# A change to a kernel

A Trainium2 kernel in Tile for eight cores. Each change is traced through the code before it is run; then its result is given, and at the end why.

## The inputs

From the reference program:

~~~python
kernel_name = 'mk_seq_postln_d1_jaxref_r2_eff1e5'
_drawn_inputs = setup_float32
def setup_float32(seed: int=0):
    np.random.seed(seed)
    _w = jnp.asarray
    def _L0_attn_setup():
        import jax, jax.numpy as jnp
        import numpy as np
        import math
        NUM_RFS = 512
        DIM = 512
        OUT_DIM = 512
        B, S = (4, 1024)
        def _rfs(xw, ab, AB, gs):
            dot_products = jnp.einsum('...d,rd->...r', xw, ab[:, None] * gs)
            correction = (0.5 * jnp.sum(xw * xw, axis=-1))[..., None] * (ab * ab)
            return 1.0 / math.sqrt(NUM_RFS) * AB * jnp.exp(dot_products - correction)
        key = jax.random.key(0)
        k1, k2, k3, k4 = jax.random.split(key, 4)
        x = jax.random.normal(k1, (B, S, DIM), dtype=jnp.float32) * 0.03
        input_weights = jax.random.normal(k2, (OUT_DIM, DIM), dtype=jnp.float32) * 0.03
        xis = jax.random.uniform(k3, (NUM_RFS,), dtype=jnp.float32) * 0.5
        proj_matrix = jax.random.normal(k4, (NUM_RFS, DIM), dtype=jnp.float32)
        return {'x': x, 'input_weights': input_weights, 'xis': xis, 'proj_matrix': proj_matrix}
    _L0_attn_in = _L0_attn_setup()
    def _L0_ffn_setup():
        import jax, jax.numpy as jnp
        import numpy as np
        INPUT_SIZE = 512
        OUTPUT_SIZE = 512
        key = jax.random.key(0)
        kx, kt, kp, ktn, kpn = jax.random.split(key, 5)
        x = jax.random.normal(kx, (8, 1024, INPUT_SIZE), dtype=jnp.float32)
        theta = jax.random.normal(kt, (INPUT_SIZE, OUTPUT_SIZE), dtype=jnp.float32) * 0.02
        phi = jax.random.normal(kp, (INPUT_SIZE, OUTPUT_SIZE), dtype=jnp.float32) * 0.02
        theta_noise = jax.random.normal(ktn, (INPUT_SIZE, OUTPUT_SIZE), dtype=jnp.float32) * 0.01
        phi_noise = jax.random.normal(kpn, (INPUT_SIZE, OUTPUT_SIZE), dtype=jnp.float32) * 0.01
        return {'x': x, 'theta': theta, 'phi': phi, 'theta_noise': theta_noise, 'phi_noise': phi_noise}
    _L0_ffn_in = _L0_ffn_setup()
    _d = {'L0_attn_x': _L0_attn_in['x'], 'L0_attn_input_weights': _L0_attn_in['input_weights'], 'L0_attn_xis': _L0_attn_in['xis'], 'L0_attn_proj_matrix': _L0_attn_in['proj_matrix'], 'L0_ffn_theta': _L0_ffn_in['theta'], 'L0_ffn_phi': _L0_ffn_in['phi'], 'L0_ffn_theta_noise': _L0_ffn_in['theta_noise'], 'L0_ffn_phi_noise': _L0_ffn_in['phi_noise']}
    _x0 = _d['L0_attn_x']
    _d['L0_attn_x'] = jax.random.normal(jax.random.fold_in(jax.random.key(0), 1), (4, 2048, 512), dtype=_x0.dtype)
    del _x0
    return _d
def setup_float32(seed=0):
    import zlib
    import numpy as np
    out = dict(_drawn_inputs(seed))
    spreads = {}
    factors = {'L0_ffn_theta': 8.0, 'L0_ffn_theta_noise': 8.0}
    for name, (base, spread) in spreads.items():
        noise = np.random.default_rng([zlib.crc32(name.encode()), seed]).standard_normal(out[name].shape)
        drawn = base * np.exp(spread * noise) if base else spread * noise
        out[name] = jnp.asarray(drawn.astype(out[name].dtype))
    for name, factor in factors.items():
        out[name] = (out[name] * factor).astype(out[name].dtype)
    return out
def setup_inputs():
    return {k: jnp.asarray(v).astype(jnp.bfloat16) for k, v in setup_float32(0).items()}
~~~

## The kernel

This version passes the check below.

~~~python
import math
from concourse import bass, mybir
from concourse.libnrt import PhysicalAddress, get_dma_mask_from_physical, logical_to_physical_core_id
ALL = ("core_a", "core_b", "hbm")
ACT = mybir.ActivationFunctionType
ALU = mybir.AluOpType
BF16 = mybir.dt.bfloat16
F32 = mybir.dt.float32
NARMS = 128
NEAR = (1, 2, 3)
FAR = (4, 5, 6, 7)
def input_shard_spec():
    return {
        "L0_attn_x": (("core_a", "core_b"), "hbm", None),
        "L0_attn_input_weights": (ALL, None),
        "L0_ffn_theta": (None, ALL),
        "L0_ffn_phi": (None, ALL),
        "L0_ffn_theta_noise": (None, ALL),
        "L0_ffn_phi_noise": (None, ALL),
    }
def kernel(tc, ins, outs):
    nc = tc.nc
    x = ins["L0_attn_x"]
    w = ins["L0_attn_input_weights"]
    xis = ins["L0_attn_xis"]
    g = ins["L0_attn_proj_matrix"]
    out = outs[0]
    out_v = out[:, :, :].rearrange("b (h p j) d -> p (b h) j d", h=2, p=128, j=8)
    groups = [list(range(8))]
    PI = math.pi
    NJ = 8
    EPS = 1e-5
    with (
        tc.sbuf_pool(name="const", bufs=1) as cp,
        tc.sbuf_pool(name="work", bufs=3) as wp,
        tc.psum_pool(name="ps", bufs=2) as pp,
    ):
        xs = cp.tile([128, NJ, 512], BF16, name="xs")
        xv = x[0, :, :].rearrange("(p j) d -> p j d", j=NJ)
        gs = cp.tile([128, 4, 512], BF16, name="gs")
        ws = cp.tile([64, 512], BF16, name="ws")
        tp = cp.tile([128, 2, 2, 4, 64], BF16, name="tp")
        abc = cp.tile([128, 4], BF16, name="abc")
        abr = cp.tile([128, 512], BF16, name="abr")
        tpn = ["theta", "theta_noise", "phi", "phi_noise"]
        def load_tp(eng, i):
            eng.dma_start(out=tp[:, i // 2, i % 2], in_=ins["L0_ffn_" + tpn[i]][:, :].rearrange("(k p) o -> p k o", p=128))
        nc.sync.dma_start(out=gs[:], in_=g[:, :].rearrange("(t p) d -> p t d", p=128))
        nc.scalar.dma_start(out=xs[:, 0:4], in_=xv[:, 0:4])
        nc.sync.dma_start(out=ws[:], in_=w[:, :])
        nc.sync.dma_start(out=abr[:], in_=xis[None, :].to_broadcast([128, 512]))
        nc.sync.dma_start(out=abc[:], in_=xis[:].rearrange("(t p) -> p t", p=128))
        load_tp(nc.gpsimd, 0)
        load_tp(nc.gpsimd, 1)
        load_tp(nc.scalar, 2)
        load_tp(nc.scalar, 3)
        nc.sync.dma_start(out=xs[:, 4:8], in_=xv[:, 4:8])
        warm = cp.tile([128, 512], BF16, name="warm")
        ident = cp.tile([128, 128], BF16, name="ident")
        mean1 = cp.tile([128, 128], F32, name="mean1")
        nega = cp.tile([128, 512], BF16, name="nega")
        ab = cp.tile([128, 4], F32, name="ab")
        bia = cp.tile([128, 4], F32, name="bia")
        gT = cp.tile([128, 4, 512], BF16, name="gT")
        wT = cp.tile([128, 4, 64], BF16, name="wT")
        xT = cp.tile([128, 4, 1024], BF16, name="xT")
        x4 = cp.tile([128, 4, 1024], BF16, name="x4")
        x2 = cp.tile([128, 2, 1024], BF16, name="x2")
        xsq = cp.tile([128, 1024], BF16, name="xsq")
        w4 = cp.tile([128, 4, 64], BF16, name="w4")
        w2 = cp.tile([128, 2, 64], BF16, name="w2")
        wsq = cp.tile([128, 64], BF16, name="wsq")
        ang = cp.tile([128, 2, 256], F32, name="ang")
        rnd = cp.tile([128, 2, 256], F32, name="rnd")
        trig = cp.tile([128, 2, 4, 64], F32, name="trig")
        cs_mine = cp.tile([128, 2, 4, 64], BF16, name="cs_mine")
        w_mine = cp.tile([128, 4, 64], BF16, name="w_mine")
        w_all = cp.tile([128, 4, 8, 64], BF16, name="w_all")
        cs_all = cp.tile([128, 8, 8, 64], BF16, name="cs_all")
        recv = cp.tile([128, 7, NJ, 512], BF16, name="recv")
        fT = cp.tile([128, 4, 1024], BF16, name="fT")
        yT = cp.tile([128, 4, 1024], BF16, name="yT")
        res = cp.tile([128, NJ, 512], BF16, name="res")
        blk = lambda b: slice(b * 512, (b + 1) * 512)
        c128 = lambda k: slice(k * 128, (k + 1) * 128)
        MAGIC = 12582912.0
        def transpose_x(j, tag, square):
            pt = pp.tile([128, 4, 128], BF16, name="pt", tag=tag)
            for k in range(4):
                nc.tensor.transpose(pt[:, k], xs[:, j, c128(k)], ident[:])
            nc.vector.tensor_copy(xT[:, :, c128(j)], pt[:])
            if square:
                nc.scalar.activation(x4[:, :, c128(j)], pt[:], ACT.Square)
        def sumsq_x(b):
            sl = blk(b)
            nc.vector.tensor_tensor(x2[:, :, sl], x4[:, 0:2, sl], x4[:, 2:4, sl], ALU.add)
            nc.vector.tensor_tensor(xsq[:, sl], x2[:, 0, sl], x2[:, 1, sl], ALU.add)
        def feat_main(ps, b, t):
            for k in range(4):
                nc.tensor.matmul(ps, gT[:, k, c128(t)], xT[:, k, blk(b)], start=(k == 0), stop=False)
        def feat_corr(ps, b, t):
            nc.tensor.matmul(ps, nega[:, c128(t)], xsq[:, blk(b)], start=False, stop=True)
        def feat_exp(ps, b, t):
            nc.scalar.activation(fT[:, t, blk(b)], ps, ACT.Exp, bias=bia[:, t : t + 1], scale=ab[:, t : t + 1])
        def stage2(b, o):
            ps = pp.tile([128, 512], F32, name="ps2", tag="mm")
            for t in range(4):
                nc.tensor.matmul(
                    ps[:], w_all[:, t, 2 * o : 2 * o + 2, :].rearrange("p a f -> p (a f)"), fT[:, t, blk(b)],
                    start=(t == 0), stop=(t == 3),
                )
            return ps
        def stage2_add(ps, b, o):
            nc.vector.tensor_tensor(yT[:, o, blk(b)], ps[:], xT[:, o, blk(b)], ALU.add)
        class Tile3:
            def __init__(self, j, halves):
                self.j, self.halves, self.n = j, halves, 512 // halves
            def alloc(self):
                self.ri = pp.tile([128, 2, 512], F32, name="ri", tag="ri")
                self.yp = pp.tile([128, 512], F32, name="yp", tag="yp")
                self.sq = wp.tile([128, 2, 512], BF16, name="sq")
                self.s = wp.tile([128, 512], BF16, name="s")
                self.h = wp.tile([128, 512], BF16, name="h")
                self.u = wp.tile([128, 512], BF16, name="u")
                self.yj = wp.tile([128, 512], BF16, name="yj")
                self.acc = wp.tile([128, 4], F32, name="acc")
                self.st = wp.tile([128, 2, 6], F32, name="st")
                self.mv = wp.tile([128, 2], F32, name="mv")
                self.sm = wp.tile([128, 4], F32, name="sm")
                self.rr = wp.tile([128, 1], F32, name="rr")
            def cl(self, hf):
                return slice(hf * self.n, (hf + 1) * self.n)
            def mm(self, hf):
                cl = self.cl(hf)
                for k in range(4):
                    lhs = yT[:, k, c128(self.j)]
                    if hf == 0:
                        nc.tensor.matmul(self.yp[:, c128(k)], lhs, ident[:], start=True, stop=True)
                    for i in range(2):
                        rhs = cs_all[:, 4 * i + k].rearrange("p r o -> p (r o)")[:, cl]
                        nc.tensor.matmul(self.ri[:, i, cl], lhs, rhs, start=(k == 0), stop=(k == 3))
            def square(self, hf):
                cl = self.cl(hf)
                nc.scalar.activation(self.sq[:, :, cl], self.ri[:, :, cl], ACT.Square)
            def add(self, hf):
                cl = self.cl(hf)
                nc.vector.tensor_tensor(self.s[:, cl], self.sq[:, 0, cl], self.sq[:, 1, cl], ALU.add)
            def sqrt(self, hf):
                cl = self.cl(hf)
                nc.scalar.activation(self.h[:, cl], self.s[:, cl], ACT.Sqrt, accum_out=self.acc[:, hf : hf + 1])
            def ysq(self):
                nc.scalar.activation(self.yj[:], self.yp[:], ACT.Square, accum_out=self.acc[:, 2:3])
            def resid(self, hf):
                cl = self.cl(hf)
                nc.vector.tensor_tensor(self.u[:, cl], self.h[:, cl], self.yp[:, cl], ALU.add)
                nc.vector.bn_stats(self.st[:, hf], self.u[:, cl])
            def stats(self):
                acc, sm, mv, halves = self.acc, self.sm, self.mv, self.halves
                if halves == 2:
                    nc.vector.tensor_tensor(acc[:, 0:1], acc[:, 0:1], acc[:, 1:2], ALU.add)
                nc.vector.bn_aggr(mv[:], self.st[:, 0:halves].rearrange("p a f -> p (a f)"))
                nc.vector.scalar_tensor_tensor(sm[:, 0:1], acc[:, 0:1], -1.0 / 512, mv[:, 0:1], ALU.mult, ALU.add)
                nc.vector.tensor_tensor(sm[:, 1:2], sm[:, 0:1], sm[:, 0:1], ALU.mult)
                nc.vector.scalar_tensor_tensor(
                    sm[:, 2:3], acc[:, 2:3], 1.0 / 512, sm[:, 1:2], ALU.mult, ALU.subtract
                )
                nc.vector.tensor_scalar(sm[:, 2:3], sm[:, 2:3], EPS, EPS, ALU.add, ALU.mult)
            def sd(self):
                nc.scalar.activation(self.sm[:, 3:4], self.mv[:, 1:2], ACT.Sqrt, bias=self.sm[:, 2:3])
            def norm(self):
                nc.vector.reciprocal(self.rr[:], self.sm[:, 3:4])
                nc.vector.tensor_scalar(
                    res[:, self.j], self.u[:], self.mv[:, 0:1], self.rr[:], ALU.subtract, ALU.mult
                )
        with (
            tc.manual_schedule(engines={mybir.EngineType.PE, mybir.EngineType.DVE, mybir.EngineType.Activation}),
            tc.collective(
                replica_groups=groups, shared_outs=[w_all[:], cs_all[:], recv[:]], sems=2 + 2 * NJ
            ) as cc,
        ):
            nc.vector.memset(warm[:], 1.0)
            nc.gpsimd.affine_select(
                out=ident[:], in_=warm[:, :128], pattern=[[-1, 128]], compare_op=ALU.is_equal, fill=0.0, base=0,
                channel_multiplier=1,
            )
            nc.vector.memset(mean1[:], 1.0 / 512)
            pwm = pp.tile([128, 512], F32, name="pwm", tag="mm")
            for i in range(8):
                nc.tensor.matmul(pwm[:], warm[:, :128], warm[:], start=True, stop=True)
            for k in range(4):
                pt = pp.tile([128, 4, 128], BF16, name="pt", tag="mm" if k % 2 else "yp")
                for t in range(4):
                    nc.tensor.transpose(pt[:, t], gs[:, t, c128(k)], ident[:])
                nc.vector.tensor_copy(gT[:, k], pt[:].rearrange("p t r -> p (t r)"))
            for j in range(4):
                transpose_x(j, "mm" if j % 2 else "yp", True)
            ptw = pp.tile([128, 4, 64], BF16, name="ptw", tag="mm")
            for k in range(4):
                nc.tensor.transpose(ptw[:, k], ws[:, c128(k)], ident[:64, :64])
            nc.vector.tensor_copy(wT[:], ptw[:])
            nc.vector.tensor_tensor(w4[:], wT[:], wT[:], ALU.mult)
            nc.vector.tensor_tensor(w2[:], w4[:, 0:2], w4[:, 2:4], ALU.add)
            nc.vector.tensor_tensor(wsq[:], w2[:, 0], w2[:, 1], ALU.add)
            nc.vector.tensor_scalar(nega[:], abr[:], -0.5, None, ALU.mult)
            nc.vector.tensor_copy(ab[:], abc[:])
            nc.vector.tensor_scalar(bia[:], ab[:], -0.5 * math.log(512.0), None, ALU.add)
            sumsq_x(0)
            tpv = tp[:].rearrange("p a b k o -> p a b (k o)")
            nc.vector.scalar_tensor_tensor(ang[:, 0], tpv[:, 0, 0], PI / 2, tpv[:, 0, 1], ALU.add, ALU.add)
            nc.vector.tensor_tensor(ang[:, 1], tpv[:, 1, 0], tpv[:, 1, 1], ALU.add)
            nc.vector.tensor_scalar(ang[:], ang[:], 1.0 / (2 * PI), None, ALU.mult)
            nc.vector.tensor_scalar(rnd[:], ang[:], MAGIC, MAGIC, ALU.add, ALU.subtract)
            nc.vector.tensor_tensor(ang[:], ang[:], rnd[:], ALU.subtract)
            p0 = []
            for t in range(4):
                if t % 2 == 0:
                    pr = pp.tile([128, 2, 512], F32, name="pr", tag="ri")
                p0.append(pr[:, t % 2])
                feat_main(p0[t], 0, t)
                if t == 0:
                    pw = pp.tile([128, 4, 64], F32, name="pw", tag="mm")
                    for tt in range(4):
                        for k in range(4):
                            nc.tensor.matmul(pw[:, tt], gT[:, k, c128(tt)], wT[:, k], start=(k == 0), stop=False)
                        nc.tensor.matmul(pw[:, tt], nega[:, c128(tt)], wsq[:], start=False, stop=True)
                    for tt in range(4):
                        nc.scalar.activation(
                            w_mine[:, tt], pw[:, tt], ACT.Exp, bias=bia[:, tt : tt + 1], scale=ab[:, tt : tt + 1]
                        )
                    iw = cc.remote_dma_broadcast_einops(
                        w_all[:], w_mine[:], remote_sem=cc.sems[0], repeat="R p t f -> S p t R f"
                    )
            nc.scalar.activation(
                trig[:].rearrange("p a k o -> p (a k o)"), ang[:].rearrange("p a f -> p (a f)"), ACT.Sin, scale=6.283185
            )
            for t in range(4):
                feat_corr(p0[t], 0, t)
                feat_exp(p0[t], 0, t)
            for j in range(4, 8):
                transpose_x(j, "yp", False)
            nc.vector.tensor_tensor(x4[:, :, blk(1)], xT[:, :, blk(1)], xT[:, :, blk(1)], ALU.mult)
            sumsq_x(1)
            p1 = []
            for t in range(2):
                p1.append(pp.tile([128, 512], F32, name="ps1", tag="yp")[:])
                feat_main(p1[t], 1, t)
                if t == 0:
                    pm = pp.tile([128, 2, 64], F32, name="pm", tag="mm")
                    for k in range(4):
                        nc.tensor.matmul(pm[:], mean1[:], trig[:, :, k, :], start=(k == 0), stop=(k == 3))
                    nc.vector.tensor_tensor(
                        cs_mine[:], trig[:], pm[:].unsqueeze(2).to_broadcast([128, 2, 4, 64]), ALU.subtract
                    )
                    ic = cc.remote_dma_broadcast_einops(
                        cs_all[:], cs_mine[:].rearrange("p a k o -> p (a k) o"), remote_sem=cc.sems[1],
                        repeat="R p t f -> S p t R f",
                    )
                    cc.wait_inc(cc.sems[0], iw, acquire=[w_all[:]])
                    cc.wait_inc(cc.sems[1], ic, acquire=[cs_all[:]])
            for t in range(2):
                feat_corr(p1[t], 1, t)
                feat_exp(p1[t], 1, t)
            for o in range(4):
                stage2_add(stage2(0, o), 0, o)
            pr = pp.tile([128, 2, 512], F32, name="pr", tag="ri")
            for t in range(2, 4):
                feat_main(pr[:, t % 2], 1, t)
                feat_corr(pr[:, t % 2], 1, t)
                feat_exp(pr[:, t % 2], 1, t)
            T = [Tile3(j, 2 if j == NJ - 1 else 1) for j in range(NJ)]
            plan = {0: [0], 1: [1], 2: [2, 3]}
            for j in range(NJ):
                t = T[j]
                t.alloc()
                for hf in range(t.halves):
                    t.mm(hf)
                    t.square(hf)
                    if hf == 0 and j:
                        T[j - 1].sd()
                    t.add(hf)
                    t.sqrt(hf)
                    if hf == 0:
                        t.ysq()
                    if hf == 0 and j:
                        T[j - 1].norm()
                    if hf == 0:
                        for o in plan.get(j, []):
                            stage2_add(stage2(1, o), 1, o)
                    t.resid(hf)
                t.stats()
            T[-1].sd()
            T[-1].norm()
            for arm in tc.SwitchCoreId([mybir.EngineType.Pool, mybir.EngineType.SP], n=NARMS):
                rank = arm.logical % 8
                base = arm.logical - rank
                phys = lambda r: logical_to_physical_core_id(base + r, arm.node_id_4 & 1, trn_type="TRN2")
                pa0 = PhysicalAddress.from_phys(phys(0))
                if rank == 0:
                    cc.wait_entry_barrier(synchronizes=[recv[:]])
                    for j in range(NJ):
                        for q, rs in enumerate((NEAR, FAR)):
                            total = sum(bin(get_dma_mask_from_physical(phys(r), phys(0))).count("1") for r in rs)
                            cc.wait_inc(cc.sems[2 + 2 * j + q], total, acquire=[recv[:, rs[0] - 1 : rs[-1], j]])
                    for j in range(NJ):
                        nc.sync.dma_start(out=out_v[:, 0, j], in_=res[:, j])
                        for rs in (NEAR, FAR):
                            nc.sync.dma_start(
                                out=out_v[:, rs[0] : rs[-1] + 1, j], in_=recv[:, rs[0] - 1 : rs[-1], j]
                            )
                else:
                    mask = get_dma_mask_from_physical(arm.pa.phys, phys(0))
                    for j in range(NJ):
                        cc.remote_dma(
                            recv[:, rank - 1, j], res[:, j], remote_sem=cc.sems[2 + 2 * j + (rank >= FAR[0])],
                            pid=pa0.pnc, routing_id=pa0.rid, dma_engine_mask=mask,
                        )
~~~

## The check

Each version is built for the chip and then run in the instruction-level simulator with its race detector on. The run must end, and the outputs must be finite and agree with the reference within bounds. A version can fail by a data race, a semaphore race, a deadlock, NaN or inf, wrong values, a read of memory that it has not written, or a refusal by the build. The simulator fills memory that was never written with NaN and refuses most reads of bytes that still belong to an earlier tile. Tile gives a tile its slot at its first write; tiles of one tag take their slots in the order in which the code first writes them, while other ready work may be reordered; a deadlock over slots is found when the kernel is built.

## Change 1, to the kernel above

~~~diff
--- before.py
+++ after.py
@@ -38,6 +38,7 @@
         xs = cp.tile([128, NJ, 512], BF16, name="xs")
         xv = x[0, :, :].rearrange("(p j) d -> p j d", j=NJ)
         gs = cp.tile([128, 4, 512], BF16, name="gs")
+        gv = g[:, :].rearrange("(t p) d -> p t d", p=128)
         ws = cp.tile([64, 512], BF16, name="ws")
         tp = cp.tile([128, 2, 2, 4, 64], BF16, name="tp")
         abc = cp.tile([128, 4], BF16, name="abc")
@@ -45,15 +46,15 @@
         tpn = ["theta", "theta_noise", "phi", "phi_noise"]
         def load_tp(eng, i):
             eng.dma_start(out=tp[:, i // 2, i % 2], in_=ins["L0_ffn_" + tpn[i]][:, :].rearrange("(k p) o -> p k o", p=128))
-        nc.sync.dma_start(out=gs[:], in_=g[:, :].rearrange("(t p) d -> p t d", p=128))
-        nc.scalar.dma_start(out=xs[:, 0:4], in_=xv[:, 0:4])
+        nc.sync.dma_start(out=xs[:, 0:2], in_=xv[:, 0:2])
+        nc.scalar.dma_start(out=gs[:, 0:2], in_=gv[:, 0:2])
+        nc.sync.dma_start(out=xs[:, 2:4], in_=xv[:, 2:4])
+        nc.scalar.dma_start(out=gs[:, 2:4], in_=gv[:, 2:4])
         nc.sync.dma_start(out=ws[:], in_=w[:, :])
         nc.sync.dma_start(out=abr[:], in_=xis[None, :].to_broadcast([128, 512]))
         nc.sync.dma_start(out=abc[:], in_=xis[:].rearrange("(t p) -> p t", p=128))
-        load_tp(nc.gpsimd, 0)
-        load_tp(nc.gpsimd, 1)
-        load_tp(nc.scalar, 2)
-        load_tp(nc.scalar, 3)
+        for i in range(4):
+            load_tp(nc.sync, i)
         nc.sync.dma_start(out=xs[:, 4:8], in_=xv[:, 4:8])
         warm = cp.tile([128, 512], BF16, name="warm")
         ident = cp.tile([128, 128], BF16, name="ident")
@@ -84,13 +85,20 @@
         blk = lambda b: slice(b * 512, (b + 1) * 512)
         c128 = lambda k: slice(k * 128, (k + 1) * 128)
         MAGIC = 12582912.0
-        def transpose_x(j, tag, square):
+        junk = cp.tile([128, 1], F32, name="junk")
+        tpv = tp[:].rearrange("p a b k o -> p a b (k o)")
+        def transpose_x(j, tag):
             pt = pp.tile([128, 4, 128], BF16, name="pt", tag=tag)
             for k in range(4):
                 nc.tensor.transpose(pt[:, k], xs[:, j, c128(k)], ident[:])
             nc.vector.tensor_copy(xT[:, :, c128(j)], pt[:])
-            if square:
-                nc.scalar.activation(x4[:, :, c128(j)], pt[:], ACT.Square)
+        def transpose_g(t, tag):
+            pt = pp.tile([128, 4, 128], BF16, name="ptg", tag=tag)
+            for k in range(4):
+                nc.tensor.transpose(pt[:, k], gs[:, t, c128(k)], ident[:])
+            nc.scalar.copy(gT[:, :, c128(t)], pt[:])
+        def square_x(eng, sl):
+            eng.tensor_tensor(x4[:, :, sl], xT[:, :, sl], xT[:, :, sl], ALU.mult)
         def sumsq_x(b):
             sl = blk(b)
             nc.vector.tensor_tensor(x2[:, :, sl], x4[:, 0:2, sl], x4[:, 2:4, sl], ALU.add)
@@ -134,11 +142,11 @@
                 cl = self.cl(hf)
                 for k in range(4):
                     lhs = yT[:, k, c128(self.j)]
-                    if hf == 0:
-                        nc.tensor.matmul(self.yp[:, c128(k)], lhs, ident[:], start=True, stop=True)
                     for i in range(2):
                         rhs = cs_all[:, 4 * i + k].rearrange("p r o -> p (r o)")[:, cl]
                         nc.tensor.matmul(self.ri[:, i, cl], lhs, rhs, start=(k == 0), stop=(k == 3))
+                    if hf == 0:
+                        nc.tensor.matmul(self.yp[:, c128(k)], lhs, ident[:], start=True, stop=True)
             def square(self, hf):
                 cl = self.cl(hf)
                 nc.scalar.activation(self.sq[:, :, cl], self.ri[:, :, cl], ACT.Square)
@@ -149,26 +157,26 @@
                 cl = self.cl(hf)
                 nc.scalar.activation(self.h[:, cl], self.s[:, cl], ACT.Sqrt, accum_out=self.acc[:, hf : hf + 1])
             def ysq(self):
-                nc.scalar.activation(self.yj[:], self.yp[:], ACT.Square, accum_out=self.acc[:, 2:3])
+                nc.scalar.activation(self.yj[:], self.yp[:], ACT.Square, scale=512.0**-0.5, accum_out=self.acc[:, 2:3])
             def resid(self, hf):
                 cl = self.cl(hf)
                 nc.vector.tensor_tensor(self.u[:, cl], self.h[:, cl], self.yp[:, cl], ALU.add)
-                nc.vector.bn_stats(self.st[:, hf], self.u[:, cl])
+            def bn(self, hf):
+                nc.vector.bn_stats(self.st[:, hf], self.u[:, self.cl(hf)])
+            def aggr(self):
+                if self.halves == 2:
+                    nc.vector.tensor_tensor(self.acc[:, 0:1], self.acc[:, 0:1], self.acc[:, 1:2], ALU.add)
+                nc.vector.bn_aggr(self.mv[:], self.st[:, 0 : self.halves].rearrange("p a f -> p (a f)"))
             def stats(self):
-                acc, sm, mv, halves = self.acc, self.sm, self.mv, self.halves
-                if halves == 2:
-                    nc.vector.tensor_tensor(acc[:, 0:1], acc[:, 0:1], acc[:, 1:2], ALU.add)
-                nc.vector.bn_aggr(mv[:], self.st[:, 0:halves].rearrange("p a f -> p (a f)"))
-                nc.vector.scalar_tensor_tensor(sm[:, 0:1], acc[:, 0:1], -1.0 / 512, mv[:, 0:1], ALU.mult, ALU.add)
-                nc.vector.tensor_tensor(sm[:, 1:2], sm[:, 0:1], sm[:, 0:1], ALU.mult)
-                nc.vector.scalar_tensor_tensor(
-                    sm[:, 2:3], acc[:, 2:3], 1.0 / 512, sm[:, 1:2], ALU.mult, ALU.subtract
-                )
-                nc.vector.tensor_scalar(sm[:, 2:3], sm[:, 2:3], EPS, EPS, ALU.add, ALU.mult)
+                acc, sm, mv = self.acc, self.sm, self.mv
+                nc.vector.tensor_scalar(sm[:, 0:1], acc[:, 0:1], -1.0 / 512, mv[:, 0:1], ALU.mult, ALU.add)
+                nc.vector.tensor_scalar(sm[:, 1:2], mv[:, 1:2], EPS * EPS, None, ALU.add)
+                nc.vector.tensor_scalar(sm[:, 2:3], sm[:, 0:1], sm[:, 0:1], acc[:, 2:3], ALU.mult, ALU.subtract)
             def sd(self):
-                nc.scalar.activation(self.sm[:, 3:4], self.mv[:, 1:2], ACT.Sqrt, bias=self.sm[:, 2:3])
+                nc.scalar.activation(self.sm[:, 3:4], self.sm[:, 2:3], ACT.Sqrt, bias=self.sm[:, 1:2], scale=-EPS)
+            def recip(self):
+                nc.vector.reciprocal(self.rr[:], self.sm[:, 3:4])
             def norm(self):
-                nc.vector.reciprocal(self.rr[:], self.sm[:, 3:4])
                 nc.vector.tensor_scalar(
                     res[:, self.j], self.u[:], self.mv[:, 0:1], self.rr[:], ALU.subtract, ALU.mult
                 )
@@ -184,112 +192,146 @@
                 channel_multiplier=1,
             )
             nc.vector.memset(mean1[:], 1.0 / 512)
+            nc.scalar.activation(junk[:], warm[:, 0:1], ACT.Exp)
             pwm = pp.tile([128, 512], F32, name="pwm", tag="mm")
-            for i in range(8):
+            for i in range(6):
                 nc.tensor.matmul(pwm[:], warm[:, :128], warm[:], start=True, stop=True)
-            for k in range(4):
-                pt = pp.tile([128, 4, 128], BF16, name="pt", tag="mm" if k % 2 else "yp")
-                for t in range(4):
-                    nc.tensor.transpose(pt[:, t], gs[:, t, c128(k)], ident[:])
-                nc.vector.tensor_copy(gT[:, k], pt[:].rearrange("p t r -> p (t r)"))
-            for j in range(4):
-                transpose_x(j, "mm" if j % 2 else "yp", True)
-            ptw = pp.tile([128, 4, 64], BF16, name="ptw", tag="mm")
+            transpose_x(0, "yp")
+            transpose_x(1, "mm")
+            square_x(nc.gpsimd, slice(0, 256))
+            transpose_g(0, "yp")
+            transpose_g(1, "mm")
+            transpose_x(2, "yp")
+            transpose_x(3, "mm")
+            transpose_g(2, "yp")
+            transpose_g(3, "mm")
+            p0 = []
+            def main0(t):
+                if t % 2 == 0:
+                    p0.append(pp.tile([128, 2, 512], F32, name="pr", tag="ri"))
+                feat_main(p0[-1][:, t % 2], 0, t)
+            main0(0)
+            ptw = pp.tile([128, 4, 64], BF16, name="ptw", tag="yp")
             for k in range(4):
                 nc.tensor.transpose(ptw[:, k], ws[:, c128(k)], ident[:64, :64])
             nc.vector.tensor_copy(wT[:], ptw[:])
             nc.vector.tensor_tensor(w4[:], wT[:], wT[:], ALU.mult)
+            nc.vector.tensor_scalar(nega[:], abr[:], -0.5, None, ALU.mult)
             nc.vector.tensor_tensor(w2[:], w4[:, 0:2], w4[:, 2:4], ALU.add)
+            nc.vector.tensor_copy(ab[:], abc[:])
             nc.vector.tensor_tensor(wsq[:], w2[:, 0], w2[:, 1], ALU.add)
-            nc.vector.tensor_scalar(nega[:], abr[:], -0.5, None, ALU.mult)
-            nc.vector.tensor_copy(ab[:], abc[:])
             nc.vector.tensor_scalar(bia[:], ab[:], -0.5 * math.log(512.0), None, ALU.add)
+            square_x(nc.vector, slice(256, 512))
             sumsq_x(0)
-            tpv = tp[:].rearrange("p a b k o -> p a b (k o)")
-            nc.vector.scalar_tensor_tensor(ang[:, 0], tpv[:, 0, 0], PI / 2, tpv[:, 0, 1], ALU.add, ALU.add)
-            nc.vector.tensor_tensor(ang[:, 1], tpv[:, 1, 0], tpv[:, 1, 1], ALU.add)
-            nc.vector.tensor_scalar(ang[:], ang[:], 1.0 / (2 * PI), None, ALU.mult)
-            nc.vector.tensor_scalar(rnd[:], ang[:], MAGIC, MAGIC, ALU.add, ALU.subtract)
-            nc.vector.tensor_tensor(ang[:], ang[:], rnd[:], ALU.subtract)
-            p0 = []
+            main0(1)
+            pw = pp.tile([128, 4, 64], F32, name="pw", tag="mm")
+            for tt in range(4):
+                for k in range(4):
+                    nc.tensor.matmul(pw[:, tt], gT[:, k, c128(tt)], wT[:, k], start=(k == 0), stop=False)
+                nc.tensor.matmul(pw[:, tt], nega[:, c128(tt)], wsq[:], start=False, stop=True)
+            for tt in range(4):
+                nc.scalar.activation(
+                    w_mine[:, tt], pw[:, tt], ACT.Exp, bias=bia[:, tt : tt + 1], scale=ab[:, tt : tt + 1]
+                )
+            iw = cc.remote_dma_broadcast_einops(
+                w_all[:], w_mine[:], remote_sem=cc.sems[0], repeat="R p t f -> S p t R f"
+            )
+            eng = nc.gpsimd
+            eng.scalar_tensor_tensor(ang[:, 0], tpv[:, 0, 0], PI / 2, tpv[:, 0, 1], ALU.add, ALU.add)
+            eng.tensor_tensor(ang[:, 1], tpv[:, 1, 0], tpv[:, 1, 1], ALU.add)
+            eng.tensor_scalar(ang[:], ang[:], 1.0 / (2 * PI), None, ALU.mult)
+            eng.tensor_scalar(rnd[:], ang[:], MAGIC, MAGIC, ALU.add, ALU.subtract)
+            eng.tensor_tensor(ang[:], ang[:], rnd[:], ALU.subtract)
+            main0(2)
+            main0(3)
+            for j in range(4, 6):
+                transpose_x(j, "yp" if j % 2 else "mm")
             for t in range(4):
-                if t % 2 == 0:
-                    pr = pp.tile([128, 2, 512], F32, name="pr", tag="ri")
-                p0.append(pr[:, t % 2])
-                feat_main(p0[t], 0, t)
-                if t == 0:
-                    pw = pp.tile([128, 4, 64], F32, name="pw", tag="mm")
-                    for tt in range(4):
-                        for k in range(4):
-                            nc.tensor.matmul(pw[:, tt], gT[:, k, c128(tt)], wT[:, k], start=(k == 0), stop=False)
-                        nc.tensor.matmul(pw[:, tt], nega[:, c128(tt)], wsq[:], start=False, stop=True)
-                    for tt in range(4):
-                        nc.scalar.activation(
-                            w_mine[:, tt], pw[:, tt], ACT.Exp, bias=bia[:, tt : tt + 1], scale=ab[:, tt : tt + 1]
-                        )
-                    iw = cc.remote_dma_broadcast_einops(
-                        w_all[:], w_mine[:], remote_sem=cc.sems[0], repeat="R p t f -> S p t R f"
-                    )
+                feat_corr(p0[t // 2][:, t % 2], 0, t)
+                feat_exp(p0[t // 2][:, t % 2], 0, t)
+            for j in range(6, 8):
+                transpose_x(j, "yp" if j % 2 else "mm")
             nc.scalar.activation(
                 trig[:].rearrange("p a k o -> p (a k o)"), ang[:].rearrange("p a f -> p (a f)"), ACT.Sin, scale=6.283185
             )
-            for t in range(4):
-                feat_corr(p0[t], 0, t)
-                feat_exp(p0[t], 0, t)
-            for j in range(4, 8):
-                transpose_x(j, "yp", False)
-            nc.vector.tensor_tensor(x4[:, :, blk(1)], xT[:, :, blk(1)], xT[:, :, blk(1)], ALU.mult)
+            nc.scalar.activation(junk[:], warm[:, 0:1], ACT.Exp)
+            square_x(nc.vector, blk(1))
             sumsq_x(1)
             p1 = []
-            for t in range(2):
-                p1.append(pp.tile([128, 512], F32, name="ps1", tag="yp")[:])
+            for t in range(4):
+                p1.append(
+                    pp.tile([128, 512], F32, name="ps1", tag="yp")[:] if t < 2
+                    else pr1[:, t % 2]
+                )
                 feat_main(p1[t], 1, t)
-                if t == 0:
-                    pm = pp.tile([128, 2, 64], F32, name="pm", tag="mm")
-                    for k in range(4):
-                        nc.tensor.matmul(pm[:], mean1[:], trig[:, :, k, :], start=(k == 0), stop=(k == 3))
-                    nc.vector.tensor_tensor(
-                        cs_mine[:], trig[:], pm[:].unsqueeze(2).to_broadcast([128, 2, 4, 64]), ALU.subtract
-                    )
-                    ic = cc.remote_dma_broadcast_einops(
-                        cs_all[:], cs_mine[:].rearrange("p a k o -> p (a k) o"), remote_sem=cc.sems[1],
-                        repeat="R p t f -> S p t R f",
-                    )
-                    cc.wait_inc(cc.sems[0], iw, acquire=[w_all[:]])
-                    cc.wait_inc(cc.sems[1], ic, acquire=[cs_all[:]])
-            for t in range(2):
+                if t == 1:
+                    pr1 = pp.tile([128, 2, 512], F32, name="pr", tag="ri")
+            pm = pp.tile([128, 2, 64], F32, name="pm", tag="mm")
+            for k in range(4):
+                nc.tensor.matmul(pm[:], mean1[:], trig[:, :, k, :], start=(k == 0), stop=(k == 3))
+            nc.vector.tensor_tensor(
+                cs_mine[:], trig[:], pm[:].unsqueeze(2).to_broadcast([128, 2, 4, 64]), ALU.subtract
+            )
+            ic = cc.remote_dma_broadcast_einops(
+                cs_all[:], cs_mine[:].rearrange("p a k o -> p (a k) o"), remote_sem=cc.sems[1],
+                repeat="R p t f -> S p t R f",
+            )
+            cc.wait_inc(cc.sems[0], iw, acquire=[w_all[:]])
+            cc.wait_inc(cc.sems[1], ic, acquire=[cs_all[:]])
+            for t in range(4):
                 feat_corr(p1[t], 1, t)
                 feat_exp(p1[t], 1, t)
+            nc.scalar.activation(junk[:], warm[:, 0:1], ACT.Sqrt)
             for o in range(4):
                 stage2_add(stage2(0, o), 0, o)
-            pr = pp.tile([128, 2, 512], F32, name="pr", tag="ri")
-            for t in range(2, 4):
-                feat_main(pr[:, t % 2], 1, t)
-                feat_corr(pr[:, t % 2], 1, t)
-                feat_exp(pr[:, t % 2], 1, t)
             T = [Tile3(j, 2 if j == NJ - 1 else 1) for j in range(NJ)]
-            plan = {0: [0], 1: [1], 2: [2, 3]}
-            for j in range(NJ):
-                t = T[j]
+            for j in range(NJ - 1):
+                t, q = T[j], T[j - 1] if j else None
                 t.alloc()
-                for hf in range(t.halves):
-                    t.mm(hf)
-                    t.square(hf)
-                    if hf == 0 and j:
-                        T[j - 1].sd()
-                    t.add(hf)
-                    t.sqrt(hf)
-                    if hf == 0:
-                        t.ysq()
-                    if hf == 0 and j:
-                        T[j - 1].norm()
-                    if hf == 0:
-                        for o in plan.get(j, []):
-                            stage2_add(stage2(1, o), 1, o)
-                    t.resid(hf)
-                t.stats()
-            T[-1].sd()
-            T[-1].norm()
+                t.mm(0)
+                t.square(0)
+                if q:
+                    q.aggr()
+                t.add(0)
+                if q:
+                    q.stats()
+                t.sqrt(0)
+                if q:
+                    q.sd()
+                t.ysq()
+                if j < 4:
+                    stage2_add(stage2(1, j), 1, j)
+                t.resid(0)
+                if q:
+                    q.recip()
+                t.bn(0)
+                if q:
+                    q.norm()
+            t, q = T[-1], T[-2]
+            t.alloc()
+            t.mm(0)
+            t.square(0)
+            q.aggr()
+            t.mm(1)
+            t.add(0)
+            q.stats()
+            t.sqrt(0)
+            q.sd()
+            t.square(1)
+            t.resid(0)
+            q.recip()
+            t.bn(0)
+            q.norm()
+            t.add(1)
+            t.sqrt(1)
+            t.ysq()
+            t.resid(1)
+            t.bn(1)
+            t.aggr()
+            t.stats()
+            t.sd()
+            t.recip()
+            t.norm()
             for arm in tc.SwitchCoreId([mybir.EngineType.Pool, mybir.EngineType.SP], n=NARMS):
                 rank = arm.logical % 8
                 base = arm.logical - rank
~~~

### Trace

1. The diff, in order.
 - Loads: `gs` and `xs[:, 0:4]` split into halves over sync and scalar; new view `gv`; all four `load_tp` on sync.
 - New tile `junk` [128,1] F32; `tpv` moved up.
 - `transpose_x` loses its Square; `transpose_g(t)` copies PSUM to `gT` on ScalarE; `square_x(eng, sl)` squares `xT` into `x4`.
 - `Tile3`: identity matmul after the two `ri` matmuls; `ysq` gains a scale; `stats` split into `bn`, `aggr`, `stats`; `sd` takes new operands; `recip` split off.
 - Prologue: new order, tags mm/yp/ri; `ang`/`rnd` on gpsimd; `junk` activations.
 - Block 1: all four groups open before the waits; `pr1` holds t=2,3.
 - Main loop re-pipelined, last tile unrolled.

2. Loads. `gv[:, 0:2]` and `gv[:, 2:4]` cover t=0..3; `xv` 0:2, 2:4, 4:8 cover j=0..7. `load_tp` i=0..3 fills every `tp[:, i//2, i%2]`. All bytes read later are written. `tpv` is only a view of `tp`, so its earlier place changes no access. `junk` holds four bytes per partition.

3. Is `gT` laid out as before? Formerly `gT[:, k]` received `pt[:, t]` = transpose of `gs[:, t, c128(k)]`, in column block t. Now for t=0, `pt[:, k]` is that same transpose and goes to `gT[:, k, 0:128]`; for t=3, to columns 384:512. Shapes [128,4,128] match on both sides. ScalarE may read PSUM of any dtype by the Trainium skill's PSUM page, and the output is SBUF. Layout identical.

4. Who writes `x4` before `sumsq_x(0)`? gpsimd writes 0:256 after `transpose_x(0)` and `(1)`, which produce `xT` 0:256. Vector writes 256:512 after j=2,3. Block 1 is written by vector after j=4..7. Operands on gpsimd are SBUF only, so its lack of a PSUM port does not matter. Values: `pt` and `xT` hold the same bf16 data, so the squares agree. `sumsq_x(0)` reads a tile written by Pool, and Tile adds that wait.

5. Are the `ang` operations legal on gpsimd? `ang`, `rnd` and `tp` are SBUF. The calls are elementwise, each Q7 core staying in its own partitions, so the stale cross-core case does not arise. The rounding with `MAGIC` needs fp32 after each step; the skill says the ordinary elementwise path computes in fp32. Whether `scalar_tensor_tensor` is accepted on that engine the Trainium skill does not say; a residual doubt stays. Sin reads `ang` after the last subtract by a tracked dependency.

6. Can prologue slots form a cycle? PE, DVE and Activation follow code order. First writes under mm: pwm, x1, g1, x3, g3, pw, x4, x6, pm, then stage2 tiles. With two slots, x1 is on slot 1, g1 replaces pwm, x3 replaces x1, g3 replaces g1, pw replaces x3, x4 replaces g3, x6 replaces pw, pm replaces x4. Every replaced tile has its last reader earlier in the code: x6 waits for the four `w_mine` exps, which need `gT`, `wT`, `nega`, `wsq`, `ab`, `bia`, all earlier. Under yp: x0, g0, x2, g2, ptw, x5, x7, ps1, ps1, then T tiles; the first ps1 replaces x5. Under ri: p0 pair, p0 pair, pr1, T0. pr1 is first written by `feat_main` at t=2, after `feat_exp` for t=0,1 in the code. mm 2 banks + yp 2 + ri 4 = 8 banks, as before. All edges point backward.

7. Is `pr1` defined when used? At t=0 and t=1 the conditional takes `pp.tile`. After `feat_main` at t=1, `pr1` is assigned. At t=2 the else branch takes `pr1[:, 0]`, at t=3 `pr1[:, 1]`. Defined.

8. Does an open group lose its has_written bits? `p0[0][:, 0]` stays open from `main0(0)` until `feat_corr`. Each half of `pr` is 2 KiB, a whole bank, and only one group starts there. Both ps1 tiles and the `pr1` halves likewise have a bank each; pm is in another. In `pw`, four groups of 64 columns share a bank, but group tt finishes its `nega` matmul before tt+1 starts. No partial sum is overwritten.

9. Are the collective waits still correctly placed? `iw` is issued after `w_mine` is written, `ic` after `cs_mine`; `wait_inc` on sems[0] and sems[1] both precede the first `stage2` and `mm`, with the same counts and acquires. Pool now also runs the `ang` chain, which needs only `tp` and not any remote increment, and `ic` depends on it through Sin. A wait ordered ahead of `ic` on Pool would be circular, but the code puts `ang` and `ic` first.

10. Tile arithmetic. `ysq` with scale 512^-0.5 accumulates mean(y²) in acc[2]. `sm0` = -sum(h)/512 + mean(u) = mean(y). `sm1` = var + EPS². `sm2` = mean(y)² − mean(y²). `sd` = sqrt(−EPS·sm2 + sm1) = sqrt(var + EPS² + EPS·var(y)). Formerly the bias was (var(y)+EPS)·EPS: equal, and positive. Two pointer scalars, `sm[:, 0:1]` and `acc[:, 2:3]`, are both F32, as the skill requires.

11. Main loop by hand. j=0: no q; stage2(1,0) writes `yT[:, 0]` of block 1. j=1: `q.aggr` reads st and acc of tile 0, written by `bn` and `sqrt` one trip earlier; `q.stats` needs `ysq` of tile 0, also earlier; then sd, recip, norm. j=3 writes the last o=3, and j=4 first reads columns 512:640, so all four are there. j=6: q is tile 5. Work tiles: three slots, and tile j-3 has its `norm` in trip j-2. T[j].yp replaces T[j-2].yp, last read by `resid` in trip j-2.

12. Last tile. `mm(0)` writes ri columns 0:256 in both banks and yp fully; `square(0)` reads. `mm(1)` then starts groups in 256:512 of those banks: bits are cleared, finished data stay, and Tile orders the same-bank read before the write. `q` is tile 6, with aggr, stats, sd, recip, norm all called. `aggr` of tile 7 adds acc[0]+acc[1] after `sqrt(1)`, and `st[:, 0:2]` has both halves after `bn(1)`. `ysq` on ScalarE and `resid` on VectorE touch one yp bank; bank-level tracking serializes them. res[7] is complete before the send.

13. `junk` reads `warm` after its memset and is never read; the extra Exp and Sqrt only move table loads. Exp(1) is finite.

14. Weighing: no fault was found. The riskiest new access is the open block 1 accumulation in `pr1` across the collective waits, closed by each half owning its bank and by the earlier `feat_exp` releases. The remaining doubt is acceptance of the gpsimd `scalar_tensor_tensor`. The forecast is a pass.

Verdict before the run: it passes the check (chance of passing: 82 in 100).

### Result

The version was refused by the build.

~~~text
ValueError: I-263: Engine Pool is invalid for TensorScalarPtr instruction. Must be DVE. A scalar_tensor_tensor runs only on the Vector engine (DVE), and the compiler refuses the program. Use nc.vector.scalar_tensor_tensor
~~~

## Trying a fix

The build refuses a TensorScalarPtr instruction on Pool and says that scalar_tensor_tensor runs only on DVE. The change set `eng = nc.gpsimd`, so `eng.scalar_tensor_tensor(ang[:, 0], ...)` is that call; steps 5 and 14 left it as a doubt. It is the only scalar_tensor_tensor left in the version, because the rewritten `stats` uses tensor_scalar. The repair must issue this one call on VectorE and may leave the four later calls of the chain on `eng`. Splitting it into two Pool calls would also do, but the DVE call is one line and keeps the arithmetic that passed before.

~~~diff
--- before.py
+++ after.py
@@ -238,5 +238,5 @@
             )
             eng = nc.gpsimd
-            eng.scalar_tensor_tensor(ang[:, 0], tpv[:, 0, 0], PI / 2, tpv[:, 0, 1], ALU.add, ALU.add)
+            nc.vector.scalar_tensor_tensor(ang[:, 0], tpv[:, 0, 0], PI / 2, tpv[:, 0, 1], ALU.add, ALU.add)
             eng.tensor_tensor(ang[:, 1], tpv[:, 1, 0], tpv[:, 1, 1], ALU.add)
             eng.tensor_scalar(ang[:], ang[:], 1.0 / (2 * PI), None, ALU.mult)
~~~

The refused instruction now sits on the engine that the message names. VectorE waits there only for the `tp` loads, and Tile orders the Pool scaling of `ang` after both writers, so no circular wait appears. No tile or byte is added. The first refusal may hide another: `eng.tensor_scalar` and the Pool tensor_tensor calls have not yet been shown to build. A pass is likely. Chance of passing: 82 in 100.

The patched version passed the check.

The run confirms that moving this one call to VectorE cures the fault for the check, and that the other Pool calls of the chain build; the patched version was not run on a chip. The patch gives up a part of the change: the first call of the `ang` chain, with its two additions, is on VectorE again. Splitting the call at the same place into Pool's tensor_tensor and tensor_scalar would likely keep the whole chain there; no run shown tested it.

## Why change 1 failed

The rule that decides the case is about the instruction form, not its memory or its values: a scalar_tensor_tensor exists on the Vector engine alone. The rule comes from the build's message. Before the change the call stood as `nc.vector.scalar_tensor_tensor`, and the two in the old `stats` were on `nc.vector` too, so none of them met the refusal.

On a chip. The build refuses this version, so no program exists and nothing reaches a chip.

The trace in hindsight. Step 5 left the deciding point open. It reached the very call and wrote "a residual doubt stays"; it had argued from SBUF operands and fp32 arithmetic, which settle memory and values but not whether the engine has the instruction. Step 14 repeated the doubt and still forecast a pass, which was wrong. The change of engine is visible in the diff, and the refusing rule is in the message.

Step 9 was loose as well: it guarded against a wait on Pool ahead of `ic`, but `cc.wait_inc` by default executes nothing and holds no engine; later accesses to the buffers in `acquire=` wait for the count. Step 11 slipped in saying that `q.aggr` reads `acc` of tile 0: with one half, `aggr` reads only `st`, and `acc` is first read in `stats`. Step 1 slipped in saying that `bn` was split off `stats`: `bn_stats` stood in `resid` before. None of these slips has a part in the refusal.

To carry over. When a change moves an elementwise chain from the Vector engine to gpsimd, check each instruction form separately: SBUF operands do not make it legal, and scalar_tensor_tensor runs only on the Vector engine.
